# A change to a kernel

A Trainium2 kernel in raw Bass. Each change is traced through the code before it is run; then its result is given, and at the end why.

## The inputs

From the reference program:

~~~python
kernel_name = 'mk_xattn_ffn_d2_seqx_r8_73e73a'
~~~

The reference program's inputs, by name, type and shape:

~~~text
x: float32 [16, 128, 256]
ctx_2048: float32 [16, 128, 256]
mask_Bx1x2048_fk1: float32 [16, 1, 256]
L0_xattn_Wq: float32 [128, 128]
L0_xattn_bq: float32 [128]
L0_xattn_Wk: float32 [128, 128]
L0_xattn_bk: float32 [128]
L0_xattn_Wv: float32 [128, 128]
L0_xattn_bv: float32 [128]
L0_ffn_shared_w1: float32 [2, 256, 176]
L0_ffn_shared_b1: float32 [2, 176]
L0_ffn_shared_w2: float32 [2, 176, 256]
L0_ffn_shared_b2: float32 [2, 256]
L0_ffn_routed_w1: float32 [16, 256, 176]
L0_ffn_routed_b1: float32 [16, 176]
L0_ffn_routed_w2: float32 [16, 176, 256]
L0_ffn_routed_b2: float32 [16, 256]
L0_ffn_centroids: float32 [16, 256]
L0_ffn_bias: float32 [16]
L1_xattn_decay: float32 []
L1_xattn_W_in: float32 [256, 256]
L1_xattn_b_in: float32 [256]
L1_xattn_W_out: float32 [256, 256]
L1_xattn_b_out: float32 [256]
L1_xattn_gamma: float32 [256]
L1_xattn_beta: float32 [256]
L1_ffn_W_q: float32 [256, 128]
L1_ffn_keys: float32 [2, 64, 64]
L1_ffn_down_embed: float32 [512, 256]
L1_ffn_up_embed: float32 [512, 256]
L1_ffn_gate_w: float32 [256, 1024]
L1_ffn_up_w: float32 [256, 1024]
L1_ffn_down_w: float32 [1024, 256]
~~~

## The kernel

This version passes the check below. Parts that the changes do not touch are left out, as marked.

~~~python
from contextlib import ExitStack
import concourse.bass as bass
from concourse import mybir
from concourse.bass import ds
F32 = mybir.dt.float32
F16 = mybir.dt.float16
BF16 = mybir.dt.bfloat16
U32 = mybir.dt.uint32
ALU = mybir.AluOpType
ACT = mybir.ActivationFunctionType
AX = mybir.AxisListType
P = 128
NB = 16
D = 256
HEADS = 16
HD = P // HEADS
ST = D // P
# ... lines 18 to 30 left out
C = D // P
# ... lines 32 to 35 left out
EXPERTS, SHARED, FF = 16, 2, 176
# ... lines 37 to 63 left out
def setup_phase(nc, dram, t, scratch, w):
    with ExitStack() as ctx:
        s = Sems(ctx, nc, "setup")
        def sb(name, shape, dt=F32):
            return ctx.enter_context(nc.sbuf_tensor(name, shape, dt))
# ... lines 69 to 72 left out
        base = sb("base", [P, NB])
        power = sb("power", [P, NB])
# ... lines 75 to 90 left out
        turned = ctx.enter_context(nc.psum_tensor("turned", [P, 2 * D], F32))
# ... lines 92 to 97 left out
        for n in ["x_in", "w_in", "mask_in", "other_in", "ident", "w_turned", "w_copied",
                  "mask_turned", "mask_copied", "stats", "moments", "base", "rstd", "shift", "penalty", "penalty_out",
                  "clear", "ones", "small_in", "rows_in", "table_turned", "high", "low",
# ... lines 101 to 141 left out
        def _(pool):
# ... lines 143 to 150 left out
            pool.memset(power[:], -0.5).then_inc(s["clear"], 1)
# ... lines 152 to 157 left out
            pool.tensor_tensor(t["rstd"][:], base[:], power[:], ALU.pow).then_inc(s["rstd"], 1)
        @block.tensor
        def _(pe):
            pe.wait_ge(s["ident"], 2)
            pe.wait_ge(s["w_in"], 48)
            for i in range(3):
                turn = pe.transpose(turned[:, i * P:(i + 1) * P], w_rows[:, i, :], t["ident"][:])
# ... lines 165 to 192 left out
            for i in range(2):
                pe.wait_ge(s["mean"], i + 1)
                for c in range(C):
                    turn = pe.transpose(turned[:, c * NB:(c + 1) * NB], mean[:, i, c * P:(c + 1) * P], t["ident"][0:NB, 0:NB])
# ... lines 197 to 202 left out
        def _(act):
# ... lines 204 to 206 left out
            for i in range(2):
                act.activation(t["w_qkv"][:, i].rearrange("p (d h) -> p h d", d=HD),
                               turned[:, i * P:(i + 1) * P].rearrange("p (h d) -> p h d", d=HD), ACT.Copy).then_inc(s["w_copied"], 1)
            act.activation(t["w_qkv"][:, 2], turned[:, 2 * P:3 * P], ACT.Copy).then_inc(s["w_copied"], 1)
# ... lines 211 to 215 left out
            for src, dst in turned_cuts:
                act.activation(dst[0], src, ACT.Copy, scale=UP).then_inc(s["high"], 1)
# ... lines 218 to 220 left out
        def _(dve):
# ... lines 222 to 230 left out
            dve.tensor_scalar(penalty[:], mask_rows[:], -1.0, NEG, ALU.add, ALU.mult).then_inc(s["penalty"], 1)
            n = 1
            for i in range(7):
                dve.wait_ge(s["runs"], i + 1)
                dve.wait_ge(s["keep"], i + 1)
                dve.tensor_scalar(runs[:, n:2 * n], runs[:, 0:n], keep[:, i:i + 1], runs[:, n - 1:n],
                                  ALU.mult, ALU.add).then_inc(s["runs"], 1)
                dve.tensor_tensor(keep[:, i + 1:i + 2], keep[:, i:i + 1], keep[:, i:i + 1], ALU.mult).then_inc(s["keep"], 1)
# ... lines 239 to 241 left out
            dve.tensor_tensor(picked[:], runs[:], anti[:], ALU.mult).then_inc(s["weight"], 1)
# ... lines 243 to 251 left out
            dve.tensor_scalar(factors[:, 0, :], factors[:, 1, :], total[:, 0:1], 1.0 / P, ALU.mult, ALU.mult).then_inc(s["factors"], 1)
# ... lines 253 to 255 left out
            for b in range(NB):
                dve.wait_ge(s["stats"], b + 1)
                dve.bn_aggr(t["moments"][:, b, :], stats[:, b, :]).then_inc(s["moments"], 1)
            dve.wait_ge(s["moments"], NB)
            dve.tensor_scalar(base[:], t["moments"][:, :, 1], EPS, None, ALU.add).then_inc(s["base"], 1)
            dve.wait_ge(s["rstd"], 1)
            dve.scalar_tensor_tensor(out=t["shift"][:], in0=t["moments"][:, :, 0], scalar=-1.0, in1=t["rstd"][:],
                                     op0=ALU.mult, op1=ALU.mult).then_inc(s["shift"], 1)
            for i in range(3):
                dve.wait_ge(s["mean_mm"], i + 1)
                dve.tensor_copy(mean[:, i, :], ps_mean[:, i, :]).then_inc(s["mean"], 1)
                if i < 2:
                    dve.wait_ge(s["mean_turned"], i + 1)
                    dve.tensor_copy(mean_t[:, i], turned[:, 0:C * NB].rearrange("p (c b) -> p c b", c=C)).then_inc(s["mean_t"], 1)
            for i, (src, dst) in enumerate(turned_cuts):
                dve.wait_ge(s["high"], i + 1)
                dve.scalar_tensor_tensor(out=dst[1], in0=src, scalar=UP, in1=dst[0],
                                         op0=ALU.mult, op1=ALU.subtract).then_inc(s["low"], 1)
            dve.wait_ge(s["shift"], 1)
            dve.wait_ge(s["ones"], 6)
            dve.wait_ge(s["low"], len(turned_cuts))
def attention_phase(nc, dram, t, scratch, w, s):
    LAST = NB - 1
    with ExitStack() as ctx:
        def sb(name, shape, dt):
            return ctx.enter_context(nc.sbuf_tensor(name, shape, dt))
# ... lines 282 to 297 left out
        moments = sb("new_moments", [P, 2], F32)
        stage = sb("stage", [P, 2, STAGE], F32)
        stack, v_wide = t["stack"], t["v_wide"]
        def ps(name, shape):
            return ctx.enter_context(nc.psum_tensor(name, shape, F32))
# ... lines 303 to 307 left out
        for n in ["ctx_in0", "ctx_in1", "ctx_in2", "ctx_in3", "xn", "qk_mm", "qk_evac", "rest1", "part1", "part2", "parts_out",
# ... lines 309 to 312 left out
                  "slot_ones", "slot_zeros", "stats", "moments", "kept", "dve_seen"]:
# ... lines 314 to 317 left out
        def steps(eng, step):
            for k in range(-4, 4):
                step(k, k % RING, None)
            with eng.Fori(1, 3) as j:
                for r in range(RING):
                    step(j * RING + r, r, j)
            for k in range(12, 18):
                step(k, k % RING, None)
# ... lines 326 to 334 left out
        def _(sp):
            def step(k, r, j):
# ... lines 337 to 383 left out
            steps(sp, step)
        @block.tensor
        def _(pe):
# ... lines 387 to 400 left out
            def step(k, r, j):
# ... lines 402 to 447 left out
            steps(pe, step)
        @block.scalar
        def _(act):
            def step(k, r, j):
                piece = weight_piece(dram, w, stage, k, r, j)
                for u in range(HEADS):
# ... lines 454 to 464 left out
                    if u == 1 and on(n, j):
# ... lines 466 to 468 left out
                        for e in range(2):
                            act.activation(qk[:, e, :], ps_qk[:, e, :], ACT.Identity, bias=t["b_qk"][:, e:e + 1])
                            mm = act.activation(part[:, e, 0, :], ps_qk[:, e, :], ACT.Identity, bias=t["b_qk"][:, e:e + 1])
# ... lines 472 to 480 left out
                    if u == 10 and on(n, j):
                        wait(act, s["qk_mm"], n - 1)
                        act.activation(xn[:, r % 2, :], t["x"][:, ds(n, 1), :].rearrange("p o d -> p (o d)"), ACT.Identity,
                                       scale=t["rstd"][:, ds(n, 1)], bias=t["shift"][:, ds(n, 1)]).then_inc(s["xn"], 1)
# ... lines 485 to 489 left out
            steps(act, step)
        @block.vector
        def _(dve):
            def step(k, r, j):
                for u in range(HEADS):
# ... lines 495 to 504 left out
                    if on(n, j) and u == 2:
                        turned = ps_v[0:ST * HEADS, 256:256 + P]
                        wait(dve, s["max_turned"], n + 1)
                        wait(dve, s["max_out"], 32 * n)
                        dve.tensor_copy(max_part[:, 0, :], turned).then_inc(s["max_cut"], 1)
                        wait(dve, s["max_cut"], 4 * n + 1)
                        dve.tensor_tensor(max_rest[:, 0, :], turned, max_part[:, 0, :], ALU.subtract).then_inc(s["max_cut"], 1)
# ... lines 512 to 514 left out
                        dve.tensor_tensor(max_part[:, 2, :], max_rest[:, 0, :], max_part[:, 1, :], ALU.subtract).then_inc(s["max_cut"], 1)
                    n = k + 3
                    if on(n, j) and u == 4:
                        wait(dve, s["qk_evac"], n + 1)
                        wait(dve, s["part2"], n)
                        dve.tensor_tensor(rest1[:], qk[:], part[:, :, 0], ALU.subtract).then_inc(s["rest1"], 1)
# ... lines 521 to 524 left out
                    if on(n, j) and u == 8:
# ... lines 526 to 532 left out
                        for st in range(ST):
                            dst = v_wide[:, slot, st, 32:].rearrange("p (h c) -> p h c", c=32)[:, :, 0:HD]
                            mm = dve.tensor_scalar(dst, v_rows[:, st, :].rearrange("p (h d) -> p h d", d=HD),
                                                   t["mask_cols"][:, st, ds(n, 1)], None, ALU.mult)
# ... lines 537 to 545 left out
                    if on(n, j) and u == 14:
# ... lines 547 to 549 left out
                        dve.bn_aggr(moments[:], stats[:]).then_inc(s["moments"], 1)
                        wait(dve, s["moments"], n + 1)
                        dve.tensor_copy(t["moments"][:, ds(n, 1), :].rearrange("p o m -> p (o m)"), moments[:]).then_inc(s["kept"], 1)
# ... lines 553 to 555 left out
            steps(dve, step)
        @block.gpsimd
        def _(pool):
            pool.sem_inc(s["piece_low"], 2)
            def step(k, r, j):
                n = k + 3
                if on(n, j):
                    wait(pool, s["part1"], n + 1)
                    wait(pool, s["parts_out"], 16 * n)
                    pool.tensor_tensor(part[:, :, 2], rest1[:], part[:, :, 1], ALU.subtract).then_inc(s["part2"], 1)
# ... lines 566 to 572 left out
                if on(n, j):
                    wait(pool, s["inverse"], 2 * n + 2)
                    wait(pool, s["x1"], n)
                    pool.tensor_tensor(ratio[:], out_sums[:, 0, :], inverse[:], ALU.mult).then_inc(s["ratio"], 1)
                    wait(pool, s["ratio"], n + 1)
                    wait(pool, s[f"mask_in{(r + 3) % 2}"], 16 * (half(k, r, j, -1) + 1))
                    pool.tensor_tensor(masked[:], ratio[:], mask_t[:, (r + 3) % 2, :], ALU.mult).then_inc(s["masked"], 1)
# ... lines 580 to 583 left out
                if piece is not None:
                    i, _, cuts = piece
                    for c, (src, dst, scale) in enumerate(cuts):
                        pool.wait_ge(s["piece_high"], cut_count(i, c))
                        pool.tensor_tensor(dst[1], src, dst[0], ALU.subtract).then_inc(s["piece_low"], 1)
            steps(pool, step)
def lasting_tensors(ctx, nc):
    def sb(name, shape, dt=F32):
        return ctx.enter_context(nc.sbuf_tensor(name, shape, dt))
    return {
        "x": sb("x", [P, NB, D]),
        "ident": sb("ident", [P, P]),
        "moments": sb("moments", [P, NB, 2]),
        "rstd": sb("rstd", [P, NB]),
    }
def attention_tensors(ctx, nc):
    def sb(name, shape, dt=F32):
        return ctx.enter_context(nc.sbuf_tensor(name, shape, dt))
    return {
# ... lines 603 to 609 left out
        "shift": sb("shift", [P, NB]),
# ... lines 611 to 620 left out
def weight_tensors(ctx, nc):
    def sb(name, shape, dt=F16):
        return ctx.enter_context(nc.sbuf_tensor(name, shape, dt))
# ... lines 624 to 673 left out
                moves.append((q4[:, c, :, half * KDIM:(half + 1) * KDIM],
                              dram["L1_ffn_W_q"].rearrange("(p c) (r m) -> c p r m", c=C, r=2)[c]))
            moves.append((ky[half * KDIM:(half + 1) * KDIM], dram["L1_ffn_keys"].rearrange("s k n -> k s n")))
        moves.append((b2, dram["L0_ffn_routed_b2"].unsqueeze(1).broadcast_to([EXPERTS, P // EXPERTS, D])))
        return 9, moves, [(q, [w["query"][:, a].rearrange("p c r m -> p (c r m)") for a in range(2)], UP),
                          (ky, [w["keys"][:, a] for a in range(2)], UP),
                          (b2, [w["b2"][:, a] for a in range(2)], UP * EXPERTS / P)]
    return None
def mlp_tensors(ctx, nc):
    def sb(name, shape, dt=F16):
        return ctx.enter_context(nc.sbuf_tensor(name, shape, dt))
    return {
        "gate": sb("gate", [P, 2, C, INTER]),
        "up": sb("up", [P, 2, C, INTER]),
        "down": sb("down", [P, 2, INTER_K * D]),
        "table_up": sb("table_up", [P, 2, TABLE_K, D]),
# ... lines 690 to 695 stand in the diff
    STEPS = NB + 3
    with ExitStack() as ctx:
        def sb(name, shape, dt=F32):
            return ctx.enter_context(nc.sbuf_tensor(name, shape, dt))
        normed = sb("normed0", [P, SLOTS, D])
        base = sb("base0", [P, NB])
        power = sb("power0", [P, NB])
        shift = sb("route_shift", [P, NB])
        sig = sb("sig", [P, NB, EXPERTS])
        score = sb("score", [P, NB, EXPERTS])
        best = sb("best", [P, NB, 8])
        place = sb("place", [P, NB, 8], U32)
        place_f = sb("place_f", [P, NB, TOP])
        number = sb("number", [P, EXPERTS])
        hit = sb("hit", [P, NB, TOP, EXPERTS])
        member = sb("member", [P, NB, EXPERTS])
        kept = sb("kept", [P, NB, EXPERTS])
        total = sb("total2", [P, NB])
        floor = sb("floor", [P, NB])
        inverse = sb("inverse2", [P, NB])
        gate = sb("gate_rows", [P, NB, EXPERTS, P // EXPERTS])
        turned = ctx.enter_context(nc.psum_tensor("turned0", [P, SLOTS, C, D], F32))
# ... lines 718 to 724 stand in the diff
        DVE_STEPS = TOP + 6
        @block.gpsimd
        def _(pool):
            pool.memset(power[:], -0.5).then_inc(own["power"], 1)
            pool.wait_ge(own["power"], 1)
            pool.wait_ge(own["base"], 1)
            for first, last in ((0, TILES), (TILES, NB)):
                pool.tensor_tensor(t["rstd"][:, first:last], base[:, first:last], power[:, first:last], ALU.pow).then_inc(own["rstd"], 1)
            pool.iota(number[:], [[1, EXPERTS]], base=0, channel_multiplier=0, allow_small_or_imprecise_dtypes=True).then_inc(own["number"], 1)
            pool.wait_ge(own["number"], 1)
        @block.tensor
        def _(pe):
            for i in range(STEPS):
# ... lines 738 to 744 stand in the diff
                n = i - 3
                if 0 <= n < NB:
                    pe.wait_ge(s["low"], n + 1)
                    products = [(a, b, c) for a, b in HIGH_LOW for c in range(C)]
                    at = n % HALF * EXPERTS
                    for k, (a, b, c) in enumerate(products):
                        mm = pe.matmul(router[:, n // HALF, at:at + EXPERTS], x_t[:, a, c, n * P:(n + 1) * P], w["centroids"][:, b, c, :],
                                       start=(k == 0), stop=(k == len(products) - 1))
                    if n % HALF == HALF - 1:
                        mm.then_inc(own["router"], 1)
            for j in range(CHUNKS):
                if j >= 3:
                    pe.wait_ge(own["out"], j - 2)
                pe.wait_ge(own["gate"], TILES * (j + 1))
                for b in range(TILES):
                    turn = pe.transpose(turned_gates[:, j % 3, b, :], gate[:, j * TILES + b].rearrange("p e r -> p (e r)"), t["ident"][:])
                turn.then_inc(own["turned"], 1)
# ... lines 762 to 768 stand in the diff
                    act.activation(normed[:, i % SLOTS], t["x"][:, i, :], ACT.Identity, scale=t["rstd"][:, i:i + 1],
                                   bias=shift[:, i:i + 1]).then_inc(s["normed"], 1)
                n = i - 2
                if 0 <= n < NB:
                    act.wait_ge(s["turned"], n + 1)
                    act.activation(x_t[:, 0, :, n * P:(n + 1) * P], turned[:, n % SLOTS, :, 0:P], ACT.Copy).then_inc(s["high"], 1)
                if i in (HALF + 3, NB + 2):
                    h = i // NB
                    act.wait_ge(own["router"], h + 1)
                    act.activation(sig[:, h * HALF:(h + 1) * HALF], router[:, h, 0:HALF * EXPERTS].rearrange("p (b e) -> p b e", b=HALF),
                                   ACT.Sigmoid, scale=DOWN).then_inc(own["sig"], 1)
            for j in range(CHUNKS):
                act.wait_ge(own["turned"], j + 1)
                act.activation(gates[:, j * CHUNK:(j + 1) * CHUNK], turned_gates[:, j % 3].rearrange("p b m -> p (b m)"),
                               ACT.Copy).then_inc(own["out"], 1)
            act.wait_ge(own["out"], CHUNKS)
        @block.vector
        def _(dve):
            def gate_stage(h, stage):
                batches = range(h * HALF, (h + 1) * HALF)
                bs = slice(h * HALF, (h + 1) * HALF)
                step = h * DVE_STEPS
                if stage == 0:
                    dve.wait_ge(own["sig"], h + 1)
                    dve.tensor_tensor(score[:, bs], sig[:, bs], w["router_bias"][:].unsqueeze(1).broadcast_to([P, HALF, EXPERTS]), ALU.add).then_inc(own["score"], 1)
                    dve.wait_ge(own["score"], h + 1)
                    for b in batches:
                        dve.max(best[:, b, :], score[:, b, :]).then_inc(own["best"], 1)
                elif stage == 1:
                    for b in batches:
                        dve.wait_ge(own["best"], b + 1)
                        dve.max_index(place[:, b, :], best[:, b, :], score[:, b, :]).then_inc(own["place"], 1)
                elif stage == 2:
                    dve.wait_ge(own["place"], (h + 1) * HALF)
                    dve.tensor_copy(place_f[:, bs], place[:, bs, 0:TOP]).then_inc(own["step"], 1)
                    dve.wait_ge(own["step"], step + 1)
                    dve.wait_ge(own["number"], 1)
                    for k in range(TOP):
                        dve.tensor_tensor(hit[:, bs, k, :], number[:].unsqueeze(1).broadcast_to([P, HALF, EXPERTS]),
                                          place_f[:, bs, k:k + 1].broadcast_to([P, HALF, EXPERTS]), ALU.is_equal).then_inc(own["step"], 1)
                elif stage == 3:
                    dve.wait_ge(own["step"], step + TOP + 1)
                    dve.tensor_reduce(member[:, bs], hit[:, bs].rearrange("p b j e -> p b e j"), AX.X, ALU.add).then_inc(own["step"], 1)
                elif stage == 4:
                    dve.wait_ge(own["step"], step + TOP + 2)
                    dve.tensor_tensor(kept[:, bs], score[:, bs], member[:, bs], ALU.mult).then_inc(own["step"], 1)
                    dve.wait_ge(own["step"], step + TOP + 3)
                    dve.tensor_reduce(total[:, bs], kept[:, bs], AX.X, ALU.add).then_inc(own["step"], 1)
                elif stage == 5:
                    dve.wait_ge(own["step"], step + TOP + 4)
                    dve.tensor_scalar(floor[:, bs], total[:, bs], 1e-8, None, ALU.max).then_inc(own["step"], 1)
                    dve.wait_ge(own["step"], step + TOP + 5)
                    dve.reciprocal(inverse[:, bs], floor[:, bs]).then_inc(own["step"], 1)
                else:
                    dve.wait_ge(own["step"], step + TOP + 6)
                    for b in batches:
                        dve.tensor_scalar(gate[:, b], kept[:, b, :].unsqueeze(2).broadcast_to([P, EXPERTS, P // EXPERTS]),
                                          inverse[:, b:b + 1], None, ALU.mult).then_inc(own["gate"], 1)
            dve.tensor_scalar(base[:], t["moments"][:, :, 1], EPS, None, ALU.add).then_inc(own["base"], 1)
            for n, (first, last) in enumerate(((0, TILES), (TILES, NB))):
                dve.wait_ge(own["rstd"], n + 1)
# ... lines 830 to 835 stand in the diff
                    dve.tensor_tensor(x_t[:, 1, :, n * P:(n + 1) * P], turned[:, n % SLOTS, :, 0:P],
                                      x_t[:, 0, :, n * P:(n + 1) * P], ALU.subtract).then_inc(s["low"], 1)
                if HALF + 4 <= i < HALF + 4 + GATE_STAGES:
                    gate_stage(0, i - HALF - 4)
            for stage in range(GATE_STAGES):
                gate_stage(1, stage)
def row(x, b):
    return x[:, b, :] if isinstance(b, int) else x[:, ds(b, 1), :].rearrange("p o d -> p (o d)")
def stage_order(i, b):
    if isinstance(b, int) and b >= NB - TILES:
        return 3 * (NB - TILES) + i * TILES + b - (NB - TILES)
    return 3 * b + i
def y_order(b, i):
    if isinstance(b, int) and b >= NB - TILES:
        q = b - (NB - TILES)
        return 3 * (NB - TILES) + (2 * q + i if i < 2 else 2 * TILES + q)
    return 3 * b + i
class SecondAttention:
    def __init__(self, ctx, nc, t, w):
        def sb(name, shape):
            return ctx.enter_context(nc.sbuf_tensor(name, shape, F32))
# ... lines 857 to 860 left out
        self.moments = sb("mix_moments", [P, 3, TILES, 2])
        self.base = sb("mix_base", [P, 3, TILES])
        self.rstd = sb("mix_rstd", [P, 2, TILES])
        self.power = sb("mix_power", [P, 1])
        for n in ["added", "rows_in", "power", "stats", "moments", "base", "rstd", "y", "beta", "mixed", "kept", "dve_seen"]:
            self.s[n]
    def dve_stage(self, dve, stage, b, q):
        t, w, s = self.t, self.w, self.s
        sums, y, stats, moments, base, rstd = self.sums, self.y, self.stats, self.moments, self.base, self.rstd
        def take_moments(i, rows):
            dve.bn_stats(stats[:, i, q, :], rows).then_inc(s["stats"], 1)
            wait_alone(dve, s["stats"], order(i) + 1, s["dve_seen"])
            dve.bn_aggr(moments[:, i, q, :], stats[:, i, q, :]).then_inc(s["moments"], 1)
            dve.wait_ge(s["moments"], order(i) + 1)
            dve.tensor_scalar(base[:, i, q:q + 1], moments[:, i, q, 1:2], EPS, None, ALU.add).then_inc(s["base"], 1)
# ... lines 876 to 881 left out
        elif stage == 1:
            dve.wait_ge(s["rstd"], order(0) + 1)
            dve.tensor_scalar(yq, x, moments[:, 0, q, 0:1], rstd[:, 0, q:q + 1], ALU.subtract, ALU.mult).then_inc(s["y"], 1)
# ... lines 885 to 888 left out
        else:
            dve.wait_ge(s["rstd"], order(1) + 1)
            dve.scalar_tensor_tensor(out=yq, in0=yq, scalar=moments[:, 1, q, 0:1], in1=w["gamma"][:],
                                     op0=ALU.subtract, op1=ALU.mult).then_inc(s["y"], 1)
            dve.wait_ge(s["y"], y_order(b, 2) + 1)
            dve.wait_ge(s["beta"], b + 1)
            dve.scalar_tensor_tensor(out=x, in0=yq, scalar=rstd[:, 1, q:q + 1], in1=x,
                                     op0=ALU.mult, op1=ALU.add).then_inc(s["mixed"], 1)
            wait_alone(dve, s["mixed"], b + 1, s["dve_seen"])
            take_moments(2, x)
            dve.tensor_copy(row(t["moments"], b), moments[:, 2, q, :]).then_inc(s["kept"], 1)
    def pool_stage(self, pool, stage, b, q):
        t, w, s, base, rstd = self.t, self.w, self.s, self.base, self.rstd
# ... lines 902 to 905 left out
        out = rstd[:, stage, q:q + 1] if stage < 2 else t["rstd"][:, ds(b, 1)]
        pool.wait_ge(s["base"], stage_order(stage, b) + 1)
        pool.tensor_tensor(out, base[:, stage, q:q + 1], self.power[:], ALU.pow).then_inc(s["rstd"], 1)
def experts_phase(nc, dram, t, w, x_t, gates, scratch, mixer):
    UNITS = 3 + ROUTED_K
    AHEAD = 3
    with ExitStack() as ctx:
        s = Sems(ctx, nc, "moe")
        m = mixer.s
        def sb(name, shape, dt=F32):
            return ctx.enter_context(nc.sbuf_tensor(name, shape, dt))
# ... lines 917 to 921 left out
        shift = sb("moe_shift", [P, NB])
        bias = sb("shared_bias", [P, D])
# ... lines 924 to 927 left out
        for n in ["gate_high", "gate_low", "up_mm", "relu", "gated", "high", "low", "down_mm",
# ... lines 929 to 931 left out
        def mlp_quarter(j):
            moves, cuts = [], []
            for k, name in enumerate(("gate", "up")):
# ... lines 935 to 963 left out
                    for base in range(3, 6):
                        body(base, v)
                        mix(base - 3, (j - 1) * TILES + v, 0)
            with eng.Fori(TILES if mix is not None else 0, 6) as v:
                for base in range(3, 6):
                    body(base, v)
            for base in range(21, UNITS):
                body(base, 0)
        @block.sync
        def _(sp):
            sp.dma_start(mixer.sums[:], scratch["summary"].partition_broadcast(P)).then_inc(m["rows_in"], 16)
            for name in ("gamma", "beta"):
                sp.dma_start(w[name][:], dram["L1_xattn_" + name].partition_broadcast(P)).then_inc(m["rows_in"], 16)
            with sp.Fori(0, CHUNKS) as j:
                wait_alone(sp, s["mlp_low"], (j + 1) * MLP_CUTS, s["seen"])
                for dst, src in mlp_quarter(j)[0]:
# ... lines 980 to 986 stand in the diff
                rows = i.rows
                for k, (a, b) in enumerate(HIGH_LOW):
                    for c in range(C):
                        if i.shared is None:
                            lhs = w["w1"][:, a, c, ds(i.routed * P, P)]
                        else:
                            lhs = w["ws1"][:, a, c, i.shared * P:i.shared * P + rows]
                        mm = pe.matmul(ps_h[0:rows, i.buf, :], lhs, x_t[:, b, c, ds(j * CHUNK, CHUNK)],
                                       start=(k == 0 and c == 0), stop=(k == 2 and c == C - 1))
                mm.then_inc(s["up_mm"], 1)
            def down(i, j, first=False, last=False):
                pe.wait_ge(s["low"], i.n + 1 + AHEAD)
                rows = i.rows
                for q in range(TILES):
                    if first:
                        for k, (a, b) in enumerate(HIGH_LOW):
                            pe.matmul(ps_o[:, q, 0:D], gate_part[:, a, ds(j * CHUNK + q * P, P)], w["b2"][:, b, :],
                                      start=(k == 0), stop=False, skip_group_check=True)
                    for k, (a, b) in enumerate(HIGH_LOW):
                        rhs = w["w2"][:, b, ds(i.routed * D, D)] if i.shared is None else w["ws2"][0:rows, b, i.shared, :]
                        mm = pe.matmul(ps_o[:, q, 0:D], hidden[0:rows, i.buf, a, q * P:(q + 1) * P], rhs,
                                       start=False, stop=(last and k == 2), skip_group_check=True)
                mm.then_inc(s["down_mm"], 1)
            def chunk(j, last):
                def body(base, v):
                    if base + 2 < UNITS:
                        up(Tile(j, base + 2, v), j)
                    elif not last:
                        up(Tile(j + 1, base + 2 - UNITS, 0), j + 1)
                    if base == 0:
                        pe.wait_ge(m["added"], j * TILES + 1)
                    down(Tile(j, base, v), j, first=(base == 0), last=(base == UNITS - 1))
# ... lines 1019 to 1024 stand in the diff
        @block.scalar
        def _(act):
            act.activation(gate_part[:, 0, :], gates[:], ACT.Copy).then_inc(s["gate_high"], 1)
            act.sem_inc(s["relu"], AHEAD)
            def relu_of(i):
                act.wait_ge(s["up_mm"], i.n + 1)
                act.wait_ge(s["low"], i.n + 1)
                rows = i.rows
                bias = w["bs1"][0:rows, i.shared:i.shared + 1] if i.shared is not None else w["b1"][:, ds(i.routed, 1)]
                act.activation(relu[0:rows, i.buf, :], ps_h[0:rows, i.buf, :], ACT.Relu, bias=bias, scale=DOWN).then_inc(s["relu"], 1)
            def high(i, j):
                rows = i.rows
                act.wait_ge(s["down_mm"], i.n + 1)
                if i.shared is None:
                    act.wait_ge(s["gated"], j * ROUTED_K + i.routed + 1)
                else:
                    act.wait_ge(s["relu"], i.n + 1 + AHEAD)
                src = gated if i.shared is None else relu
                act.activation(hidden[0:rows, i.buf, 0, :], src[0:rows, i.buf, :], ACT.Copy).then_inc(s["high"], 1)
            with act.Fori(0, CHUNKS) as j:
                relu_of(Tile(j, 0, 0))
                def body(base, v):
                    if base + 1 < UNITS:
                        relu_of(Tile(j, base + 1, v))
                    high(Tile(j, base, v), j)
                    if base in GROWTH_AT:
                        act.wait_ge(s["grown"], 3)
                        b = j * TILES + GROWTH_AT.index(base)
                        act.activation(row(t["x"], b), row(t["x"], b), ACT.Identity, scale=grown[:, ds(b, 1)],
                                       bias=shift[:, ds(b, 1)]).then_inc(s["with_norm"], 1)
# ... lines 1055 to 1060 left out
        def _(dve):
            dve.wait_ge(s["gate_high"], 1)
            dve.tensor_tensor(gate_part[:, 1, :], gates[:], gate_part[:, 0, :], ALU.subtract).then_inc(s["gate_low"], 1)
            def chunk(j, mixes):
                def body(base, v):
                    i = Tile(j, base, v)
                    if i.shared is None:
                        dve.wait_ge(s["relu"], i.n + 1 + AHEAD)
                        dve.wait_ge(s["low"], i.n + 1)
                        dve.tensor_tensor(gated[:, i.buf, :], relu[:, i.buf, :], gates[:, ds(j * CHUNK, CHUNK)],
                                          ALU.mult).then_inc(s["gated"], 1)
                    for c in CUTS_AT.get(base, ()):
                        dve.wait_ge(s["mlp_high"], MLP_CUTS * j + c + 1)
                        src, dst = mlp_quarter(j)[1][c]
                        dve.scalar_tensor_tensor(out=dst[1], in0=src, scalar=UP, in1=dst[0],
                                                 op0=ALU.mult, op1=ALU.subtract).then_inc(s["mlp_low"], 1)
# ... lines 1077 to 1079 left out
                for q in range(TILES):
                    x = row(t["x"], j * TILES + q)
                    dve.scalar_tensor_tensor(out=x, in0=ps_o[:, q, 0:D], scalar=DOWN, in1=x,
                                             op0=ALU.mult, op1=ALU.add).then_inc(m["added"], 1)
            dve.tensor_scalar(grown[:], t["rstd"][:], 1.0, None, ALU.add).then_inc(s["grown"], 1)
            dve.scalar_tensor_tensor(out=shift[:], in0=t["moments"][:, :, 0], scalar=-1.0, in1=t["rstd"][:],
                                     op0=ALU.mult, op1=ALU.mult).then_inc(s["grown"], 1)
            dve.tensor_tensor(bias[:], w["bs2"][:, 0], w["bs2"][:, 1], ALU.add).then_inc(s["grown"], 1)
# ... lines 1088 to 1095 left out
        def _(pool):
            pool.sem_inc(s["low"], AHEAD)
            pool.sem_inc(m["added"], 1)
            pool.sem_inc(s["mlp_low"], MLP_CUTS)
            pool.memset(mixer.power[:], -0.5).then_inc(m["power"], 1)
            pool.wait_ge(m["power"], 1)
            pool.wait_ge(m["rows_in"], 48)
            def chunk(j, mixes):
                def body(base, v):
                    i = Tile(j, base, v)
                    pool.wait_ge(s["high"], i.n + 1)
                    src = gated if i.shared is None else relu
                    pool.tensor_tensor(hidden[0:i.rows, i.buf, 1, :], src[0:i.rows, i.buf, :], hidden[0:i.rows, i.buf, 0, :],
                                       ALU.subtract).then_inc(s["low"], 1)
                    if base in GROWTH_AT:
                        b = j * TILES + GROWTH_AT.index(base)
                        pool.wait_ge(s["with_norm"], b + 1)
                        pool.tensor_tensor(row(t["x"], b), row(t["x"], b), bias[:], ALU.add).then_inc(s["with_bias"], 1)
# ... lines 1114 to 1117 left out
def query_phase(nc, t, w, x_t, s, mixer, routing, best):
    SLOTS = 3
    STEPS = NB + 9
    SETS = 2 * TOKENS // P // CHUNKS
    done = NB
    with ExitStack() as ctx:
        def sb(name, shape, dt=F32):
            return ctx.enter_context(nc.sbuf_tensor(name, shape, dt))
        q = sb("q_line", [P, 2 * TOKENS], F16)
        normed = sb("normed1", [P, SLOTS, D])
        shift = sb("query_shift", [P, NB])
        turned = ctx.enter_context(nc.psum_tensor("turned1", [P, SLOTS, C, D], F32))
        ps_q = ctx.enter_context(nc.psum_tensor("ps_q", [P, 2, CHUNK], F32))
        ps_r = ctx.enter_context(nc.psum_tensor("ps_r", [P, 2, CHUNK], F32))
        own = Sems(ctx, nc, "query")
        for n in ["query_mm", "high", "low", "key_mm", "out", "best", "shift"]:
            own[n]
        block = ctx.enter_context(nc.Block())
        line = q[:].rearrange("p (n r) -> p r n", r=2)
        def chunk_at(i, lag):
            j = (i - lag) // TILES
            return j if (i - lag) % TILES == 0 and 0 <= j < CHUNKS else None
        @block.tensor
        def _(pe):
            for i in range(STEPS):
# ... lines 1143 to 1149 stand in the diff
                j = chunk_at(i, 6)
                if j is not None:
                    pe.wait_ge(s["low"], done + TILES * (j + 1))
                    for r in range(2):
                        if j > 0:
                            pe.wait_ge(own["low"], 2 * j + r - 1)
                        for k, (a, b) in enumerate(HIGH_LOW):
                            for c in range(C):
                                mm = pe.matmul(ps_q[:, r, :], w["query"][:, a, c, r, :], x_t[:, b, c, j * CHUNK:(j + 1) * CHUNK],
                                               start=(k == 0 and c == 0), stop=(k == 2 and c == C - 1))
                        mm.then_inc(own["query_mm"], 1)
                j = chunk_at(i, 10)
                if j is not None:
                    pe.wait_ge(own["low"], 2 * j + 2)
                    if j >= 2:
                        pe.wait_ge(own["out"], j - 1)
                    for n in range(SETS):
                        tile = j * SETS + n
                        for a in range(2):
                            mm = pe.matmul(ps_r[:, j % 2, n * KEYS:(n + 1) * KEYS], q[:, tile * P:(tile + 1) * P],
                                           w["keys"][:, a, tile // NB, :], start=(a == 0), stop=(a == 1))
                    mm.then_inc(own["key_mm"], 1)
        @block.scalar
        def _(act):
            for i in range(STEPS):
                if i < NB:
                    act.wait_ge(own["shift"], 1 if i < NB - TILES else 2)
                    if i >= SLOTS:
                        act.wait_ge(s["turned"], done + i - SLOTS + 1)
                    act.activation(normed[:, i % SLOTS], t["x"][:, i, :], ACT.Identity, scale=t["rstd"][:, i:i + 1],
                                   bias=shift[:, i:i + 1]).then_inc(s["normed"], 1)
                n = i - 2
                if 0 <= n < NB:
                    act.wait_ge(s["turned"], done + n + 1)
                    act.activation(x_t[:, 0, :, n * P:(n + 1) * P], turned[:, n % SLOTS, :, 0:P], ACT.Copy).then_inc(s["high"], 1)
                j = chunk_at(i, 8)
                if j is not None:
                    for r in range(2):
                        act.wait_ge(own["query_mm"], 2 * j + r + 1)
                        act.activation(line[:, r, j * CHUNK:(j + 1) * CHUNK], ps_q[:, r, :], ACT.Copy, scale=DOWN).then_inc(own["high"], 1)
                j = chunk_at(i, 11)
                if j is not None:
                    act.wait_ge(own["key_mm"], j + 1)
                    act.activation(routing[:, j * SETS:(j + 1) * SETS, :], ps_r[:, j % 2, :].rearrange("p (g k) -> p g k", g=SETS),
                                   ACT.Copy, scale=DOWN).then_inc(own["out"], 1)
            act.wait_ge(own["high"], 2 * CHUNKS)
            act.wait_ge(own["out"], CHUNKS)
        @block.gpsimd
        def _(pool):
            for stage in range(3):
# ... lines 1200 to 1202 left out
        def _(dve):
            def take_shift(first, last):
                dve.scalar_tensor_tensor(out=shift[:, first:last], in0=t["moments"][:, first:last, 0], scalar=-1.0,
                                         in1=t["rstd"][:, first:last], op0=ALU.mult, op1=ALU.mult).then_inc(own["shift"], 1)
            take_shift(0, NB - TILES)
            for i in range(STEPS):
                if i < 3 * TILES:
                    mixer.dve_stage(dve, i // TILES, NB - TILES + i % TILES, i % TILES)
                if i == 3 * TILES:
                    dve.wait_ge(mixer.s["kept"], NB)
                    dve.wait_ge(mixer.s["rstd"], 3 * NB)
                    take_shift(NB - TILES, NB)
                n = i - 2
                if 0 <= n < NB:
                    dve.wait_ge(s["high"], done + n + 1)
                    dve.tensor_tensor(x_t[:, 1, :, n * P:(n + 1) * P], turned[:, n % SLOTS, :, 0:P],
                                      x_t[:, 0, :, n * P:(n + 1) * P], ALU.subtract).then_inc(s["low"], 1)
                j = chunk_at(i, 9)
                if j is not None:
                    for r in range(2):
                        dve.wait_ge(own["high"], 2 * j + r + 1)
                        part = line[KDIM:P, r, j * CHUNK:(j + 1) * CHUNK]
                        dve.scalar_tensor_tensor(out=part, in0=ps_q[KDIM:P, r, :], scalar=DOWN, in1=part,
                                                 op0=ALU.mult, op1=ALU.subtract).then_inc(own["low"], 1)
                j = chunk_at(i, 12)
                if j is not None:
                    dve.wait_ge(own["out"], j + 1)
                    for n in range(j * SETS, (j + 1) * SETS):
                        dve.max(best[:, n, :], routing[:, n, :]).then_inc(own["best"], 1)
            dve.wait_ge(own["best"], 2 * NB)
            dve.wait_ge(own["low"], 2 * CHUNKS)
def ffn_phase(nc, dram, t, w, x_t, routing, best):
    with ExitStack() as ctx:
        s = Sems(ctx, nc, "ffn")
        def sb(name, shape, dt=F32):
            return ctx.enter_context(nc.sbuf_tensor(name, shape, dt))
# ... lines 1239 to 1258 left out
        for n in ["gate_mm", "up_mm", "act_g", "prod", "high", "low", "down_mm", "table_mm", "act_e", "weight",
                  "turned", "wt_high", "wt_low", "row_mm", "added", "stored", "seen",
# ... lines 1261 to 1265 left out
        def _(pe):
# ... lines 1267 to 1271 left out
            def up(i, j):
                n = j * K + i
                pe.wait_ge(s["prod"], n + 1)
                for which, name in ((0, "gate"), (1, "up")):
                    product(ps_g[:, i % 2, which, :], lambda a, c: w[name][:, a, c, i * P:(i + 1) * P],
                            lambda b, c: x_t[:, b, c, ds(j * CHUNK, CHUNK)], True, True).then_inc(s[name + "_mm"], 1)
            def down(i, j):
                n = j * K + i
                pe.wait_ge(s["low"], n + 2)
# ... lines 1281 to 1293 left out
            def turn(q, j):
# ... lines 1295 to 1297 left out
                mm.then_inc(s["turned"], 1)
# ... lines 1299 to 1319 left out
        def _(act):
# ... lines 1321 to 1324 left out
            with act.Fori(0, CHUNKS) as j:
                for i in range(K):
# ... lines 1327 to 1332 left out
                    act.activation(hidden[:, i % 2, 0, :], prod[:, i % 2, :], ACT.Copy).then_inc(s["high"], 1)
# ... lines 1334 to 1339 left out
                    if i % 2 == 1:
                        q = i // 2
                        m = j * TILES + q
                        act.wait_ge(s["turned"], m + 2)
# ... lines 1344 to 1346 left out
        def _(dve):
# ... lines 1348 to 1353 left out
            dve.sem_inc(s["turned"], 1)
            dve.sem_inc(s["low"], 1)
            for i in range(8):
                dve.tensor_tensor(pairs[:, :, i, :], best[:, NB:2 * NB, :], best[:, 0:NB, i:i + 1].broadcast_to([P, NB, 8]),
# ... lines 1358 to 1362 left out
            dve.tensor_tensor(lowered[:], top[:], top[:, :, 0:1].broadcast_to([P, NB, 8]), ALU.subtract).then_inc(s["lowered"], 1)
# ... lines 1364 to 1374 left out
            with dve.Fori(0, CHUNKS) as j:
                for i in range(K):
# ... lines 1377 to 1379 left out
                    dve.wait_ge(s["low"], n + 1)
                    dve.scalar_tensor_tensor(out=prod[:, i % 2, :], in0=ps_g[:, i % 2, 1, :], scalar=DOWN, in1=act_g[:, i % 2, :],
                                             op0=ALU.mult, op1=ALU.mult).then_inc(s["prod"], 1)
                    if i % 2 == 0:
# ... lines 1384 to 1386 left out
                        dve.tensor_tensor(pair_exp[:], *table_pairs(key_exp, m), ALU.mult).then_inc(s["pair_exp"], 1)
                        dve.wait_ge(s["pair_sum"], m + 1)
                        dve.wait_ge(s["pair_exp"], m + 1)
                        dve.scalar_tensor_tensor(out=picks[:, 0:TABLE - 1], in0=pair_sum[:].rearrange("p i j -> p (i j)")[:, 0:TABLE - 1],
                                                 scalar=top[:, ds(m, 1), 7:8].rearrange("p o k -> p (o k)"),
                                                 in1=pair_exp[:].rearrange("p i j -> p (i j)")[:, 0:TABLE - 1], op0=ALU.is_ge, op1=ALU.mult,
                                                 accum_out=listed[:]).then_inc(s["picks"], 1)
                        dve.wait_ge(s["picks"], 2 * m + 1)
                        dve.tensor_tensor(picks[:, TABLE - 1:TABLE], total[:, ds(m, 1)], listed[:], ALU.subtract).then_inc(s["picks"], 1)
                        dve.wait_ge(s["picks"], 2 * m + 2)
                        dve.wait_ge(s["act_e"], m + 1)
                        dve.wait_ge(s["turned"], m + 1)
                        dve.scalar_tensor_tensor(out=weight[:, q % 2, :], in0=picks[:],
                                                 scalar=inverse[:, ds(m, 1)], in1=act_e[:, q % 2, :],
                                                 op0=ALU.mult, op1=ALU.mult).then_inc(s["weight"], 1)
                    if i % 2 == 1:
# ... lines 1403 to 1405 left out
                        dve.tensor_tensor(weight_t[:, q % 2, 1].rearrange("p k n -> p (k n)"), ps_e[:, q % 2, :],
                                          weight_t[:, q % 2, 0].rearrange("p k n -> p (k n)"), ALU.subtract).then_inc(s["wt_low"], 1)
                dve.wait_ge(s["row_mm"], j * TILES + TILES + 2)
                for q in range(TILES):
                    x = t["x"][:, ds(j * TILES + q, 1), :].rearrange("p o d -> p (o d)")
                    dve.scalar_tensor_tensor(out=x, in0=ps_o[:, q // 2, q % 2, :], scalar=DOWN, in1=x,
                                             op0=ALU.mult, op1=ALU.add).then_inc(s["added"], 1)
        @block.gpsimd
        def _(pool):
            pool.tensor_tensor(key_exp[:], routing[:], best[:, :, 0:1].broadcast_to([P, 2 * NB, KEYS]), ALU.subtract).then_inc(s["key_low"], 1)
            with pool.Fori(0, CHUNKS) as j:
                for i in range(K):
                    n = j * K + i
                    pool.wait_ge(s["high"], n + 1)
                    pool.tensor_tensor(hidden[:, i % 2, 1, :], prod[:, i % 2, :], hidden[:, i % 2, 0, :], ALU.subtract).then_inc(s["low"], 1)
        @block.sync
        def _(sp):
            with sp.Fori(0, CHUNKS) as j:
                wait_alone(sp, s["added"], j * TILES + (TILES + 1), s["seen"])
                sp.dma_start(dram["out"][ds(j * TILES, TILES)].rearrange("b p d -> p b d"), t["x"][:, ds(j * TILES, TILES), :]).then_inc(s["stored"], 16)
            sp.wait_ge(s["stored"], 16 * CHUNKS)
def two_layers(nc, dram):
    scratch = scratch_tensors(nc)
    with ExitStack() as ctx:
        t = lasting_tensors(ctx, nc)
        w = weight_tensors(ctx, nc)
        turn = Sems(ctx, nc, "turn")
        for n in ["normed", "turned", "high", "low"]:
            turn[n]
        with ExitStack() as inner:
            attention = dict(t, **attention_tensors(inner, nc))
            setup_phase(nc, dram, attention, scratch, w)
            sems = Sems(inner, nc, "att")
            attention_phase(nc, dram, attention, scratch, w, sems)
            sems.clear()
        w.update(mlp_tensors(ctx, nc))
        x_t = ctx.enter_context(nc.sbuf_tensor("x_t", [P, 2, C, TOKENS], F16))
        mixer = SecondAttention(ctx, nc, t, w)
        with nc.sbuf_tensor("gates", [P, TOKENS], F32) as gates:
            route_phase(nc, t, w, x_t, turn, gates)
            experts_phase(nc, dram, t, w, x_t, gates, scratch, mixer)
        with (nc.sbuf_tensor("routing", [P, 2 * NB, KEYS], F32) as routing,
              nc.sbuf_tensor("best_keys", [P, 2 * NB, 8], F32) as best):
            query_phase(nc, t, w, x_t, turn, mixer, routing, best)
            ffn_phase(nc, dram, t, w, x_t, routing, best)
INPUTS = [
    "x", "ctx_2048", "mask_Bx1x2048_fk1", "L0_xattn_Wq", "L0_xattn_bq", "L0_xattn_Wk",
# ... lines 1453 to 1473 left out
~~~

## The check

Each version is built for the chip and then run in the instruction-level simulator with its race detector on. The run must end, and the outputs must be finite and agree with the reference within bounds. A version can fail by a data race, a semaphore race, a deadlock, NaN or inf, wrong values, a read of memory that it has not written, or a refusal by the build. The simulator fills memory that was never written with NaN and refuses most reads of bytes that still belong to an earlier tile.

## Change 1, to the kernel above

~~~diff
--- before.py
+++ after.py
@@ -690,6 +690,10 @@
         "gamma": sb("gamma", [P, D], F32),
         "beta": sb("beta", [P, D], F32),
     }
+def on_dve(i):
+    return i % 2 == 1 and i < NB // 2 + 4
+def on_act(i):
+    return sum(not on_dve(b) for b in range(i))
 def route_phase(nc, t, w, x_t, s, gates):
     HALF = NB // 2
     SLOTS = 3
@@ -718,7 +722,7 @@
         router = ctx.enter_context(nc.psum_tensor("router", [P, 2, CHUNK], F32))
         turned_gates = ctx.enter_context(nc.psum_tensor("turned_gates", [P, 3, TILES, P], F32))
         own = Sems(ctx, nc, "route")
-        for n in ["power", "base", "rstd", "shift", "router", "number", "sig", "score", "best", "place", "step", "gate", "turned", "out"]:
+        for n in ["power", "base", "rstd", "shift", "router", "number", "sig", "score", "best", "place", "step", "gate", "turned", "out", "normed"]:
             own[n]
         block = ctx.enter_context(nc.Block())
         GATE_STAGES = 7
@@ -738,7 +742,10 @@
                 if i < NB:
                     if i >= SLOTS:
                         pe.wait_ge(s["low"], i - SLOTS + 1)
-                    pe.wait_ge(s["normed"], i + 1)
+                    if on_dve(i):
+                        pe.wait_ge(own["normed"], i // 2 + 1)
+                    else:
+                        pe.wait_ge(s["normed"], on_act(i + 1))
                     for c in range(C):
                         turn = pe.transpose(turned[:, i % SLOTS, c, 0:P], normed[:, i % SLOTS, c::C], t["ident"][:])
                     turn.then_inc(s["turned"], 1)
@@ -762,7 +769,7 @@
         @block.scalar
         def _(act):
             for i in range(STEPS):
-                if i < NB:
+                if i < NB and not on_dve(i):
                     act.wait_ge(own["shift"], 1 if i < TILES else 2)
                     if i >= SLOTS:
                         act.wait_ge(s["turned"], i - SLOTS + 1)
@@ -830,6 +837,11 @@
                 dve.scalar_tensor_tensor(out=shift[:, first:last], in0=t["moments"][:, first:last, 0], scalar=-1.0,
                                          in1=t["rstd"][:, first:last], op0=ALU.mult, op1=ALU.mult).then_inc(own["shift"], 1)
             for i in range(STEPS):
+                if i < NB and on_dve(i):
+                    if i >= SLOTS:
+                        dve.wait_ge(s["turned"], i - SLOTS + 1)
+                    dve.tensor_scalar(normed[:, i % SLOTS], t["x"][:, i, :], t["moments"][:, i, 0:1], t["rstd"][:, i:i + 1],
+                                      ALU.subtract, ALU.mult).then_inc(own["normed"], 1)
                 n = i - 2
                 if 0 <= n < NB:
                     dve.wait_ge(s["high"], n + 1)
@@ -980,7 +992,6 @@
                     sp.dma_start(dst, src).then_inc(s["mlp_in"], 16)
         @block.tensor
         def _(pe):
-            pe.wait_ge(s["gate_low"], 1)
             pe.sem_inc(s["down_mm"], AHEAD)
             def up(i, j):
                 pe.wait_ge(s["relu"], i.n + 1)
@@ -1019,6 +1030,7 @@
                 tiles(pe, j, body)
             for base in range(2):
                 up(Tile(0, base, 0), 0)
+            pe.wait_ge(s["gate_low"], 1)
             with pe.Fori(0, CHUNKS - 1) as j:
                 chunk(j, last=False)
             chunk(CHUNKS - 1, last=True)
@@ -1143,7 +1155,7 @@
                 if i < NB:
                     if i >= SLOTS:
                         pe.wait_ge(s["low"], done + i - SLOTS + 1)
-                    pe.wait_ge(s["normed"], done + i + 1)
+                    pe.wait_ge(s["normed"], on_act(NB) + i + 1)
                     for c in range(C):
                         turn = pe.transpose(turned[:, i % SLOTS, c, 0:P], normed[:, i % SLOTS, c::C], t["ident"][:])
                     turn.then_inc(s["turned"], 1)
~~~

### Trace

1. The hunks in order.
 - Module functions `on_dve(i)` and `on_act(i)` are added. With `NB = 16`, `on_dve` holds for odd i below 12.
 - `route_phase` creates a semaphore `own["normed"]`.
 - The PE route wait splits into `own["normed"]` at `i // 2 + 1` and `s["normed"]` at `on_act(i + 1)`.
 - The ACT branch that writes `normed[:, i % SLOTS]` skips the tiles given to DVE.
 - DVE gains a `tensor_scalar` that writes `normed[:, i % SLOTS]` from `t["x"]`, `t["moments"]` and `t["rstd"]`.
 - In `experts_phase`, `pe.wait_ge(s["gate_low"], 1)` moves from before the `sem_inc` to after the first two `up` calls.
 - In `query_phase`, the PE wait on `s["normed"]` starts from `on_act(NB)` instead of `done`.

2. Split and counts. DVE takes 1, 3, 5, 7, 9, 11. ACT takes 0, 2, 4, 6, 8, 10, 12, 13, 14, 15, which is ten tiles.
 - DVE tile waits: i = 1 gives 1, i = 5 gives 3, i = 11 gives 6. These equal the running count of DVE increments.
 - ACT tile waits: `on_act(1)` = 1, `on_act(3)` = 2, `on_act(11)` = 6 for i = 10, `on_act(13)` = 7 for i = 12, `on_act(16)` = 10 for i = 15. These also match.
 - Each semaphore has one incrementing engine, so no wait can be met by a foreign increment. The new semaphore sits in the creation list with the others.

3. Query count. `s["normed"]` belongs to `turn`, which lives across both phases. It leaves routing at 10. Query ACT increments it once for every i from 0 to 15, so tile i needs 10 + i + 1: 11 at i = 0, 26 at i = 15. The new expression gives those. Does any other wait in query use a base that has moved? `turned`, `high` and `low` use `done = NB`, and routing still increments each of those 16 times, since the transposes, the ACT copies and the DVE subtractions are not skipped. Those bases remain right.

4. Slot reuse in `normed`, three slots. Before DVE writes tile i it runs `dve.wait_ge(s["turned"], i - SLOTS + 1)`.
 - i = 1: slot 1 has no earlier user in the phase and no wait is needed.
 - i = 3: slot 0, needs turned 1, so the transposes of tile 0 have finished reading.
 - i = 11: slot 2, needs turned 9, so tile 8 has been read.
 Could DVE overwrite an ACT write still in flight? The earlier tile i − 3 is even and ACT's. PE waited for its `s["normed"]` before transposing, and `turned` follows, so the chain ACT, PE, DVE is closed. The reverse case, ACT i = 4 over DVE's tile 1 in slot 1, waits `turned` 2, which follows PE's `own["normed"]` wait. ACT i = 14 reuses slot 2 from tile 11 and waits `turned` 12. The increment hangs on the last transpose of a tile, and the Trainium skill's TensorE page states that matmuls complete in program order, so it covers both transposes.

5. Operands of the added instruction. `t["x"][:, i, :]` is [128, 256] F32 and so is the output. The scalars `t["moments"][:, i, 0:1]` and `t["rstd"][:, i:i + 1]` are both [128, 1] F32, which satisfies the rule of the Trainium skill's DVE pages that two pointer scalars share a dtype. All are in SBUF and start at partition 0.
 Who wrote `rstd`? Pool, in two halves, each incrementing `own["rstd"]`. DVE's preceding loop waits `own["rstd"]` 1 and then 2 before the i loop, so all sixteen columns are present. The moments come from the preceding phase and are already read by the unchanged `base` and `shift` instructions. No routing instruction writes `x` or `moments`.
 The value: (x − mean) · rstd equals rstd · x + (−mean · rstd), up to rounding. The new path does not read `shift`, so no shift wait is missing on it.

6. Does the new wait make a cycle? DVE at i = 3 needs turned 1, from PE at i = 0, which needs only ACT's tile 0. PE at i = 3 needs low 1, produced by DVE at i = 2, then `own["normed"]` 2, produced by DVE at i = 3.
 At i = 11: DVE needs turned 9 from PE i = 8. PE i = 8 needs low 6, from DVE i = 7, and ACT's tile 8. DVE then waits high 10, which needs turned 10 from PE i = 9, whose normed tile DVE wrote at i = 9. Each edge goes to an earlier trip or an earlier line of the same trip.
 Gate work: DVE at i = 12 waits `sig` 1; ACT at i = 11 supplies it after `router` 1; PE supplies that at i = 10 after low 8, done by DVE at i = 9. PE i = 10 needs ACT's tile 10, itself gated on turned 8 only. From i = 12 on, ACT makes all tiles, so the gate stages on DVE do not sit in front of a normalisation. No cycle appears.

7. Waits that went with ACT's skipped tiles. On odd i ACT no longer waits `turned` i − 2 or `shift`. The following `high` copy waits `turned` n + 1 = i − 1 itself, which is stronger. `shift` 1 is still waited at i = 0 and `shift` 2 at i = 4 (or at the first ACT tile past `TILES`, whose value is not printed), before those tiles read their columns. PSUM `turned` gets no new accessor, and PE's `low` guard is unchanged.

8. Moved `gate_low` wait. What do the two early `up` calls touch? They write `ps_h` and read `ws1` or `w1` and `x_t`, not `gate_part`. The only printed PE reads of `gate_part` are in `down(first=True)`, inside `chunk`, which comes after the wait in its new place. `x_t` is finished in the routing block.
 Does releasing `down_mm` by 3 earlier expose anything? It lets ACT's `high` pass its `down_mm` wait sooner. `high` writes `hidden`, still guarded by `relu` or `gated`, and neither is `gate_part`. The +3 remains in front of all PE's matmul increments, and tile 3 needs value 4, which requires a real `down`.
 Deadlock: `up(0)` needs `relu` 1, and ACT's `sem_inc(s["relu"], AHEAD)` waits for nothing of PE. `gate_low` depends on ACT and DVE alone, each at the head of its queue.

9. Bank conflict from the earlier `up`? During it ACT and DVE work on `gates` and `gate_part`, whose first is an SBUF tensor; `gate_part`'s declaration is left out, though PE reads it as a stationary operand, which comes from SBUF. `relu_of` waits `up_mm` before reading `ps_h`. No overlap is shown.

10. Weighing. The riskiest new access is DVE's write of `normed` over a slot ACT filled and PE reads; `dve.wait_ge(s["turned"], i - SLOTS + 1)` closes it, and the split PE waits close the read side. The counter carried into query is corrected to 10. No fault was found, so the forecast is a pass, with rounding near a top-k tie as a small remaining risk.

Verdict before the run: it passes the check (chance of passing: 95 in 100).

### Result

The version passed the check.

## Why change 1 passed

A near version failed with a semaphore race:

~~~text
SemaphoreRace: Activation (I-5832) increments semaphore 101:turn_normed1 from 6 to 7 and is not ordered after PE (I-5690)'s wait for it >= 6, which can be met by DVE (I-5895) (incremented it to 6) and also by this update: on hardware the wait may pass after either.
~~~

From that version to this one (the hunks that bear on the fault; 4 others are left out):

~~~diff
--- before.py
+++ after.py
@@ -691,4 +691,8 @@
         "beta": sb("beta", [P, D], F32),
     }
+def on_dve(i):
+    return i % 2 == 1 and i < NB // 2 + 4
+def on_act(i):
+    return sum(not on_dve(b) for b in range(i))
 def route_phase(nc, t, w, x_t, s, gates):
     HALF = NB // 2
@@ -719,11 +723,9 @@
         turned_gates = ctx.enter_context(nc.psum_tensor("turned_gates", [P, 3, TILES, P], F32))
         own = Sems(ctx, nc, "route")
-        for n in ["power", "base", "rstd", "shift", "router", "number", "sig", "score", "best", "place", "step", "gate", "turned", "out"]:
+        for n in ["power", "base", "rstd", "shift", "router", "number", "sig", "score", "best", "place", "step", "gate", "turned", "out", "normed"]:
             own[n]
         block = ctx.enter_context(nc.Block())
         GATE_STAGES = 7
         DVE_STEPS = TOP + 6
-        def on_dve(i):
-            return i % 2 == 1 and i < HALF + 4
         @block.gpsimd
         def _(pool):
@@ -741,5 +743,8 @@
                     if i >= SLOTS:
                         pe.wait_ge(s["low"], i - SLOTS + 1)
-                    pe.wait_ge(s[f"normed{i % 2}"], i // 2 + 1)
+                    if on_dve(i):
+                        pe.wait_ge(own["normed"], i // 2 + 1)
+                    else:
+                        pe.wait_ge(s["normed"], on_act(i + 1))
                     for c in range(C):
                         turn = pe.transpose(turned[:, i % SLOTS, c, 0:P], normed[:, i % SLOTS, c::C], t["ident"][:])
@@ -770,5 +775,5 @@
                         act.wait_ge(s["turned"], i - SLOTS + 1)
                     act.activation(normed[:, i % SLOTS], t["x"][:, i, :], ACT.Identity, scale=t["rstd"][:, i:i + 1],
-                                   bias=shift[:, i:i + 1]).then_inc(s[f"normed{i % 2}"], 1)
+                                   bias=shift[:, i:i + 1]).then_inc(s["normed"], 1)
                 n = i - 2
                 if 0 <= n < NB:
@@ -837,5 +842,5 @@
                         dve.wait_ge(s["turned"], i - SLOTS + 1)
                     dve.tensor_scalar(normed[:, i % SLOTS], t["x"][:, i, :], t["moments"][:, i, 0:1], t["rstd"][:, i:i + 1],
-                                      ALU.subtract, ALU.mult).then_inc(s[f"normed{i % 2}"], 1)
+                                      ALU.subtract, ALU.mult).then_inc(own["normed"], 1)
                 n = i - 2
                 if 0 <= n < NB:
@@ -1151,5 +1156,5 @@
                     if i >= SLOTS:
                         pe.wait_ge(s["low"], done + i - SLOTS + 1)
-                    pe.wait_ge(s[f"normed{i % 2}"], (done + i) // 2 + 1)
+                    pe.wait_ge(s["normed"], on_act(NB) + i + 1)
                     for c in range(C):
                         turn = pe.transpose(turned[:, i % SLOTS, c, 0:P], normed[:, i % SLOTS, c::C], t["ident"][:])
~~~

The easiest break was the counter that tells PE a `normed` tile is ready, since two engines now fill those tiles. The near version counted by parity: `s[f"normed{i % 2}"]`, with PE waiting for `i // 2 + 1`.

On odd tiles DVE raised `normed1` for 1, 3, 5, 7, 9 and 11, six times, and ACT then raised it for 13 and 15. PE's wait for 6 belongs to tile 11. Besides `shift`, ACT's tile 13 waits only `turned` 11, so tile 10 has been transposed, but tile 11 need not have been. Its increment is therefore ordered neither after PE's wait nor after DVE's increment for tile 11, and it could be the sixth while DVE's tile 11 is outstanding.

That fits the message: Activation takes `turn_normed1` from 6 to 7, PE waits for 6, and DVE had made it 6. The tile numbers are likely; the message gives only ids.

The passing version gives DVE `own["normed"]` and leaves `s["normed"]` to ACT. PE picks one with `if on_dve(i)` and waits `i // 2 + 1` or `on_act(i + 1)`. Each wait can then be met only by one engine's increments. Routing leaves `s["normed"]` at 10, and query waits `on_act(NB) + i + 1`, 11 to 26. For equal increments of 1, as on `turn_normed1` here, the deciding rule is that an increment which the wait does not count must be ordered after the wait or after the increments it counts; the message reports the order after the wait as missing.

The trace in hindsight. The forecast was right. Step 2 decided it: "Each semaphore has one incrementing engine", with counts of 6 for DVE and 10 for ACT; step 3 carried the 10 into query correctly. Step 10 named the slot write as riskiest, while the near run shows the shared counter was the sharper edge.

Step 6 is false in "itself gated on turned 8 only": ACT's tile 10 also waits `own["shift"]`. DVE raises that before its tile loop, so no cycle follows. Step 7 is false in "On odd i ACT no longer waits": that holds for odd i below 12; tiles 13 and 15 keep both waits.

Step 5's "in two halves" is not supported: Pool splits `rstd` at `TILES`, whose value is not printed; DVE waits for both parts, so nothing follows from it.

Step 9 could not see the left-out declaration of `gate_part` and placed it in SBUF from its use as a stationary operand. The result settles the cycle and rounding doubts for the simulated run; the chip was not run.

To carry over. When part of a counted stream of tiles moves to a second engine, check for each wait whether the other engine's later increment could reach the value first; here a counter per engine, with the next phase's base recounted, keeps every wait unambiguous.
